# A change to a kernel

A Trainium2 kernel in raw Bass. Each change is traced through the code before it is run; then its result is given, and at the end why.

## The inputs

From the reference program:

~~~python
kernel_name = 'mk_xattn_ffn_d1_seqx_r4_1ec210'
~~~

The reference program's inputs, by name, type and shape:

~~~text
x: float32 [4, 512, 512]
ctx_512: float32 [4, 1601, 128]
L0_xattn_Wq: float32 [2048, 512]
L0_xattn_w_kc_q: float32 [16, 128, 384]
L0_xattn_w_kc_kv: float32 [16, 128, 128]
L0_xattn_W_qr: float32 [16, 384, 64]
L0_xattn_W_kr: float32 [16, 128, 64]
L0_xattn_Wo: float32 [512, 2048]
L0_ffn_router_w: float32 [512, 8]
L0_ffn_router_b: float32 [8]
L0_ffn_expert_w: float32 [8, 512, 512]
L0_ffn_expert_b: float32 [8, 512]
L0_ffn_proj_w: float32 [512, 512]
L0_ffn_proj_b: float32 [512]
L0_ffn_norm_w: float32 [512]
~~~

## The kernel

This version passes the check below. Parts that the changes do not touch are left out, as marked.

~~~python
from contextlib import ExitStack
import numpy as np
import concourse.bass as bass
from concourse import mybir
F32 = mybir.dt.float32
F32R = mybir.dt.float32r
U32 = mybir.dt.uint32
I32 = mybir.dt.int32
ACT = mybir.ActivationFunctionType
ALU = mybir.AluOpType
AX = mybir.AxisListType
P = 128
B, S, D = 4, 512, 512
L, C = 1601, 128
H, K, CQ, R = 16, 128, 384, 64
E = 8
LT = (L + P - 1) // P
LR = L - (LT - 1) * P
ST = S // P
KD = D // P
QT = CQ // P
CH = 402
CHUNKS = [(c * CH, min(CH, L + 1 - c * CH), min(CH, L - c * CH)) for c in range(4)]
GROUPS = [range(4 * g, min(4 * g + 4, LT)) for g in range(4)]
HW = S // 2
NT = B * ST
LN_EPS, RMS_EPS = 1e-5, 1e-6
WK = D + 2 * CQ
LK = L + 1
OUT_STAGE = (2, 2, 3, 3)
EARLY = {"ew": [P, E * KD, D], "pb": [P, D], "rw_in": [P, KD, E], "rb": [P, E], "iota": [P, P], "ids": [P, NT],
         "x8": [P, 8, D]}
# ... lines 33 to 38 stand in the diff
    def has(self, d):
        return self.h is None or 0 <= self.h + d < H
def heads_of(eng, b, step, first=True, last=True):
    n0 = b * H
    for h in range(H + 1):
# ... lines 44 to 49 left out
def build(nc, x, kv, w_first, w_keys, w_fold, router_w, router_b, expert_w, expert_b, proj_w,
          proj_b, norm_w, rope_q, rope_k, iota, out):
    with ExitStack() as ctx:
        sem = lambda name: ctx.enter_context(nc.semaphore(name))
        x1_dram = nc.dram_tensor("x1_scratch", (P, NT, D), F32).ap()
        fold_o = nc.dram_tensor("wo_scratch", (H, P, D), F32).ap()
        x1_stored = sem("x1_stored")
        with ExitStack() as mem:
            early = {name: mem.enter_context(nc.sbuf_tensor("early_" + name, shape, F32))
                     for name, shape in EARLY.items()}
        everyone = lambda v: v.rearrange("(a n) -> a n", a=1).broadcast_to([P, v.shape[0]])
        expert_inputs = [(early["x8"][:], x1_dram[:, 0:8, :]), (early["rw_in"][:], router_w),
                         (early["iota"][:], iota[:, 0:P]), (early["ids"][:], iota[:, P:P + NT]),
                         (early["rb"][:], everyone(router_b)), (early["pb"][:], everyone(proj_b))]
# ... lines 64 to 76 stand in the diff
    sb = lambda name, shape, dt=F32: mem.enter_context(nc.sbuf_tensor(name, shape, dt))
    pair = lambda name, shape: (sb(name + "_hi", shape, F32R), sb(name + "_lo", shape, F32R))
    over = lambda stack, name, shape: stack.enter_context(nc.sbuf_tensor(name, shape, F32))
    with ExitStack() as shared:
        kv_in = over(shared, "kv_in", [P, LT, C])
        trig_k = over(shared, "trig_k", [P, 2, LT, C // 2])
    xnT = pair("xnT", [P, KD, S])
    wq_hi = sb("wq_hi", [P, D], F32R)
    with ExitStack() as shared:
        wq_in = over(shared, "wq_in", [P, D])
# ... lines 87 to 95 left out
    with ExitStack() as shared:
        x_next = over(shared, "x_next", [P, ST, D])
        stats = over(shared, "stats", [P, ST, 6])
        mv = over(shared, "mv", [P, ST, 2])
        var, std, rstd = (over(shared, name, [P, ST]) for name in ("var", "std", "rstd"))
    with ExitStack() as shared:
        straight = over(shared, "straight", [P, QT, S])
# ... lines 103 to 106 left out
    with ExitStack() as shared:
        xn = [over(shared, f"xn{p}", [P, D]) for p in (0, 1)]
# ... lines 109 to 111 left out
    kr = [[sb(f"kr{two}_{p}", [P, LK], F32R) for p in (0, 1)] for two in (0, 1)]
# ... lines 113 to 124 left out
    with ExitStack() as shared:
        kv_r, kv_t = over(shared, "kv_r", [P, LT, C]), over(shared, "kv_t", [P, LT, C])
    eT = [pair(f"eT{f}", [P, LT, HW]) for f in (0, 1)]
    psum = lambda name, shape: mem.enter_context(nc.psum_tensor(name, shape, F32))
# ... lines 129 to 132 left out
    tables_in, kv_loaded, x_in = sem("tables_in"), sem("kv_loaded"), sem("x_in")
    rotary_in = sem("rotary_in")
    x1_loaded, wk_loaded, fold_loaded = sem("x1_loaded"), sem("wk_loaded"), sem("fold_loaded")
    made_o, copied_o, o_stored = sem("made_o"), sem("copied_o"), sem("o_stored")
    wk_hi, wk_lo = sem("wk_hi"), sem("wk_lo")
    kr_ready, kr_hi, kr_lo = sem("kr_ready"), sem("kr_hi"), sem("kr_lo")
    first_kr_hi, first_kr_lo = sem("first_kr_hi"), sem("first_kr_lo")
    a_placed, b_placed = sem("a_placed"), sem("b_placed")
    wq_loaded, wr_loaded, wo_loaded = sem("wq_loaded"), sem("wr_loaded"), sem("wo_loaded")
    ident_zero, ident_ready, pad_ready = sem("ident_zero"), sem("ident_ready"), sem("pad_ready")
    stat_made, var_ready, eps_added, std_ready, rstd_ready, xn_ready = (sem("stat_made"), sem("var_ready"),
        sem("eps_added"), sem("std_ready"), sem("rstd_ready"), sem("xn_ready"))
    kv_mult, kv_roped, kv_hi, kv_lo = sem("kv_mult"), sem("kv_roped"), sem("kv_hi"), sem("kv_lo")
    pro_turned, pro_hi, pro_lo = sem("pro_turned"), sem("pro_hi"), sem("pro_lo")
    wq_hi, wq_lo, wo_hi, wo_lo = sem("wq_hi"), sem("wq_lo"), sem("wo_hi"), sem("wo_lo")
    wr_hi, wr_lo = sem("wr_hi"), sem("wr_lo")
    scores_ready, max_part, nmax_ready = sem("scores_ready"), sem("max_part"), sem("nmax_ready")
    exp_done, sum_done, recip_done = sem("exp_done"), sem("sum_done"), sem("recip_done")
    e_turned, e_hi, e_lo = sem("e_turned"), sem("e_hi"), sem("e_lo")
    pv_done, ctx_hi, ctx_lo = sem("pv_done"), sem("ctx_hi"), sem("ctx_lo")
    qa_ready, qa_hi, qa_lo = sem("qa_ready"), sem("qa_hi"), sem("qa_lo")
    qb_ready, rope_mult, rope_sum = sem("qb_ready"), sem("rope_mult"), sem("rope_sum")
    rope_hi, rope_lo = sem("rope_hi"), sem("rope_lo")
    qc_ready, qc_hi, qc_lo = sem("qc_ready"), sem("qc_hi"), sem("qc_lo")
    op_ready, op_done = sem("op_ready"), sem("op_done")
    f32 = lambda ap: ap.bitcast(F32)
    with nc.Block() as block:
        @block.sync
        def _(sp):
# ... lines 162 to 171 left out
            def load_residual(b, first):
                if not first:
                    sp.wait_ge(x1_stored, b * 16)
# ... lines 175 to 197 left out
            def place_keys(n, two, p, i):
                lo, width, _ = CHUNKS[2 * p + i]
# ... lines 200 to 253 left out
        def _(pool):
# ... lines 255 to 269 left out
            def rope(n, m):
                pool.wait_ge(rope_mult, n * 3 + max(2, m + 1))
                nc.gpsimd.tensor_tensor(straight[:, m, :], straight[:, m, :], turned_q[:, m, :], ALU.add).then_inc(rope_sum, 1)
# ... lines 273 to 305 left out
        def _(pe):
# ... lines 307 to 310 left out
            def keys(n, p, c, bank):
                if c == 0:
                    pe.wait_ge(wk_lo, n + 1)
                lo, width, _ = CHUNKS[c]
                split_product(bank[:, 0:width], [w[:] for w in wk[p]], [k[:, lo:lo + width] for k in kvT],
                              True, True).then_inc(kr_ready, 1)
            def keys_between(at, i):
# ... lines 318 to 322 left out
                lo, width, _ = CHUNKS[2 * at.p + i]
# ... lines 324 to 349 left out
            def scores(at, t, c):
                lo, width, _ = CHUNKS[c]
# ... lines 352 to 364 left out
            def turn(n, h, t, g, added=None):
                if g < 3:
                    last_key = min((GROUPS[g][-1] + 1) * P, L)
                    pe.wait_ge(exp_done, n * 16 + (4 * t + -(-last_key // CH)))
                if not (h == 0 and t == 0 and g < 2):
                    pe.wait_ge(e_lo, n * 16 + (4 * t + g - 1))
                if added is not None:
                    pe.wait_ge(op_done, added)
                for i, lt in enumerate(GROUPS[g]):
                    rows = min(P, L - lt * P)
                    mm = nc.tensor.transpose(turn_bank[g % 2][0:rows, i, :], e32[:, lt * P:lt * P + rows], ident[:])
                mm.then_inc(e_turned, 1)
# ... lines 377 to 381 left out
            def context(n, half, part, first=False):
                out = ctx_bank[:, half * HW:(half + 1) * HW]
                if part == 0:
                    pe.wait_ge(e_lo, n * 16 + (8 * half + 8))
                    if not first:
                        pe.wait_ge(ctx_lo, n * 2 + half)
                kp, ep = ((0, 0), (0, 1), (1, 0))[part]
                for lt in range(LT):
                    rows = min(P, L - lt * P)
                    mm = nc.tensor.matmul(out, kvl[kp][0:rows, lt, :], eT[half][ep][0:rows, lt, :],
# ... lines 392 to 412 left out
            def head(at):
                n = at.n
                here, before, after, later = at.has(0), at.has(-1), at.has(1), at.has(2)
                def score(t, c):
                    if here:
                        scores(at, t, c)
                def turned(t, g):
                    if here:
                        turn(n, at.h, t, g, outputs_before(n, t + 1, g, before))
                def turned_before(g):
                    if before:
                        turn(n - 1, None, ST - 1, g, outputs_before(n, 0, g, at.has(-2)))
# ... lines 425 to 445 left out
                if at.fold and here and before:
# ... lines 447 to 475 left out
                if here:
# ... lines 477 to 484 left out
                if here:
# ... lines 486 to 538 left out
        def _(act):
            def hi(out, in_):
                return nc.scalar.activation(out, in_, ACT.Copy)
# ... lines 542 to 544 left out
            def turn_hi(n, h, t, g):
                act.wait_ge(e_turned, n * 16 + (4 * t + g + 1))
                half, k = t // 2, len(GROUPS[g])
                rows = P if g < 3 else LR
                if g == 0 and t % 2 == 0 and h != 0:
                    act.wait_ge(pv_done, n * 2 + (half - 1))
                hi(eT[half][0][0:rows, 4 * g:4 * g + k, (t % 2) * P:(t % 2 + 1) * P], turn_bank[g % 2][0:rows, 0:k, :]).then_inc(e_hi, 1)
# ... lines 552 to 559 left out
            def first_keys_hi(n, two, c, bank):
                act.wait_ge(kr_ready, n * 2 + (c + 1))
                lo, width, _ = CHUNKS[c]
# ... lines 563 to 578 left out
            def context_hi(n, half):
                act.wait_ge(pv_done, n * 2 + (half + 1))
                cols = slice(half * HW, (half + 1) * HW)
                hi(ctxT[0][:, cols], ctx_bank[:, cols]).then_inc(ctx_hi, 1)
            def head(at):
                n = at.n
                here, before, after, later = at.has(0), at.has(-1), at.has(1), at.has(2)
                def turned(t, g):
                    if here:
# ... lines 588 to 591 left out
                def exps(t):
                    if here:
# ... lines 594 to 596 left out
                        for c, (lo, _, width) in enumerate(CHUNKS):
# ... lines 598 to 666 left out
            def batch(b, first, last):
# ... lines 668 to 672 left out
                if not first:
                    act.wait_ge(op_done, n0 * 4)
                    act.dma_start(x1_dram[:, bass.ds(b * ST - ST, ST), :], x1[:]).then_inc(x1_stored, 16)
# ... lines 676 to 702 left out
            act.dma_start(x1_dram[:, B * ST - ST:B * ST, :], x1[:]).then_inc(x1_stored, 16)
        @block.vector
        def _(dve):
# ... lines 706 to 717 left out
            def turn_lo(n, t, g):
                dve.wait_ge(e_hi, n * 16 + (4 * t + g + 1))
                half, k = t // 2, len(GROUPS[g])
                rows = P if g < 3 else LR
                cols = slice((t % 2) * P, (t % 2 + 1) * P)
                low(eT[half][1][0:rows, 4 * g:4 * g + k, cols], turn_bank[g % 2][0:rows, 0:k, :],
                    eT[half][0][0:rows, 4 * g:4 * g + k, cols]).then_inc(e_lo, 1)
            def reciprocal(n, p):
                dve.wait_ge(exp_done, n * 16 + 16)
                nc.vector.tensor_reduce(rsum[:], sums[:, p], AX.X, ALU.add).then_inc(sum_done, 1)
                dve.wait_ge(sum_done, n + 1)
                nc.vector.reciprocal(recip[:, p], rsum[:]).then_inc(recip_done, 1)
            def first_keys_lo(n, b, two, c, bank):
                lo, width, _ = CHUNKS[c]
# ... lines 732 to 749 left out
            def context_lo(n, half):
                dve.wait_ge(ctx_hi, n * 2 + (half + 1))
                cols = slice(half * HW, (half + 1) * HW)
                low(ctxT[1][:, cols], ctx_bank[:, cols], ctxT[0][:, cols]).then_inc(ctx_lo, 1)
            def add_output(n, p, j, first):
# ... lines 755 to 760 left out
                nc.vector.scalar_tensor_tensor(x1[:, j, :], out, recip[:, p, j:j + 1], x1[:, j, :],
                                               ALU.mult, ALU.add).then_inc(op_done, 1)
            def norm_stats(b):
# ... lines 764 to 771 left out
                nc.vector.tensor_scalar(var[:], mv[:, :, 1], LN_EPS, None, ALU.add).then_inc(eps_added, 1)
# ... lines 773 to 793 left out
            def rope_keys_sums(b):
                dve.wait_ge(kv_mult, b * 3 + 3)
                nc.vector.tensor_tensor(kv_r[:, :, 0:hc], kv_r[:, :, 0:hc], kv_t[:, :, 0:hc], ALU.subtract).then_inc(kv_roped, 1)
                nc.vector.tensor_tensor(kv_r[:, :, hc:C], kv_r[:, :, hc:C], kv_t[:, :, hc:C], ALU.add).then_inc(kv_roped, 1)
            def head(at):
                n = at.n
                here, before, after, later = at.has(0), at.has(-1), at.has(1), at.has(2)
                def maximum(t, c):
                    if here:
                        dve.wait_ge(scores_ready, n * 16 + (4 * t + c + 1))
                        nc.vector.tensor_reduce(mx[:, c:c + 1], score_bank[:, c, 0:CHUNKS[c][2]], AX.X, ALU.max).then_inc(max_part, 1)
                def shift(t):
                    if here:
                        dve.wait_ge(max_part, n * 16 + (4 * t + 4))
                        nc.vector.tensor_reduce(nmax[:, at.p, t:t + 1], mx[:], AX.X, ALU.max, negate=True).then_inc(nmax_ready, 1)
                def turned(t, g):
                    if here:
# ... lines 811 to 902 left out
            def first_rope(n, m):
                dve.wait_ge(rope_mult, n * 3 + max(2, m + 1))
                nc.vector.tensor_tensor(straight[:, m, :], straight[:, m, :], turned_q[:, m, :], ALU.add).then_inc(rope_sum, 1)
# ... lines 906 to 937 left out
            dve.wait_ge(ident_ready, 1)
            pad_keys()
            norm_stats(0)
            norm(0, 0)
# ... lines 942 to 948 stand in the diff
    z_dram = nc.dram_tensor("z_scratch", (NT * P, D), F32).ap()
    h_dram = nc.dram_tensor("h_scratch", (TILES * P, D), F32).ap()
    ew_lo = sb("ew_lo", [P, E * KD, D], F32R)
    for name, shape in list(EARLY.items())[1:-1]:
# ... lines 953 to 965 stand in the diff
        pw_in = over(whole, "pw_in", [P, KD, D])
    pw_lo = sb("pw_lo", [P, KD, D], F32R)
    pw = (sb("pw_hi", [P, KD, D], F32R), pw_lo)
    whole_weights = lambda e: pw_in[:] if e == E else early["ew"][:, e * KD:(e + 1) * KD, :]
    split_weights = lambda e: tuple(w[:] for w in pw) if e == E else tuple(w[:, e * KD:(e + 1) * KD, :] for w in ew)
# ... lines 971 to 990 stand in the diff
        ("top1", "top2", "best", "gap", "ratio", "den", "w1", "w2"))
    rev, share, tiles_of, first_tile = (sb("r_" + name, [P, E]) for name in ("rev", "share", "tiles_of", "first_tile"))
    pos, lane_of, tile_of = (sb("r_" + name, [P, 2 * NT]) for name in ("pos", "lane_of", "tile_of"))
    tile_sum = sb("r_tile_sum", [P, TAU])
    expert_of = sb("r_expert_of", [P, TAU], I32)
    place_of = sb("r_place_of", [P, 2 * NT], U32)
    token_of = sb("r_token_of", [P, TAU], U32)
    spare = sb("r_spare", [P, 1])
    ss, ms, rms, rrms = (sb("y_" + name, [P, NT]) for name in ("ss", "ms", "rms", "rrms"))
    psum = lambda name, shape: mem.enter_context(nc.psum_tensor(name, shape, F32))
    hid_bank = [psum(f"hid_bank{i}", [P, D]) for i in range(4)]
    z_bank = [psum(f"z_bank{i}", [P, KD, P]) for i in (0, 1)]
    logit_bank, count_bank = psum("logit_bank", [P, NT, 2 * E]), psum("count_bank", [P, 512])
# ... lines 1004 to 1068 stand in the diff
            for i in range(3):
                sp.wait_ge(s[f"out_stored{i}"], 16 * len(range(i, NT, 3)))
        @block.gpsimd
        def _(pool):
            nc.gpsimd.memset(ident[:], 0.0).then_inc(s["tables_set"], 1)
            pool.wait_ge(s["tables_set"], 1)
            nc.gpsimd.affine_select(out=ident[:], in_=ident[:], compare_op=ALU.not_equal, fill=1.0, base=0,
                                    pattern=[[-1, P]], channel_multiplier=1).then_inc(s["tables_ready"], 1)
            nc.gpsimd.memset(ones[:], 1.0).then_inc(s["tables_set"], 1)
            pool.wait_ge(s["tables_set"], 2)
            nc.gpsimd.affine_select(out=earlier[:], in_=ones[:], compare_op=ALU.is_gt, fill=0.0, base=0,
# ... lines 1080 to 1131 stand in the diff
                nc.tensor.matmul(out_ap, w[0], xx[0], start=first, stop=False)
                nc.tensor.matmul(out_ap, w[0], xx[1], start=False, stop=False)
                return nc.tensor.matmul(out_ap, w[1], xx[0], start=False, stop=last)
            def turn(bank, src, done):
                for k in range(KD):
                    mm = nc.tensor.transpose(bank[:, k, :], src[:, k * P:(k + 1) * P], ident[:])
                mm.then_inc(done, 1)
# ... lines 1139 to 1142 left out
            def turn_z(n):
                pe.wait_ge(s["z_ready"], n + 1)
                if n >= 2:
                    pe.wait_ge(s["z_lo"], n - 1)
                turn(z_bank[n % 2], tile_at(n), s["z_turned"])
            def route(n):
                pe.wait_ge(s["z_lo"], n + 1)
                hi, lo = zT[n % 2]
                for k in range(KD):
                    nc.tensor.matmul(logit_bank[:, n, :], hi[:, k, :], rw[:, k].rearrange("p a e -> p (a e)"),
                                     start=k == 0, stop=False)
                    mm = nc.tensor.matmul(logit_bank[:, n, 0:E], lo[:, k, :], rw[:, k, 0, :],
                                          start=False, stop=k == KD - 1)
                mm.then_inc(s["routed"], 1)
# ... lines 1157 to 1164 left out
            pe.wait_ge(s["chosen"], 1)
            nc.tensor.matmul(before_bank, earlier[:], whole(either), start=True, stop=True)
            nc.tensor.matmul(total_bank, ones[:], whole(either), start=True, stop=True).then_inc(s["counted"], 1)
            for c in range(2 * NT // 4):
                pe.wait_ge(s["here_ready"], c + 1)
                for i in range(4):
                    j = 4 * c + i
                    mm = nc.tensor.matmul(token_bank, here[c % 2][:, i, :], token[:, j // NT, j % NT, :],
                                          start=j == 0, stop=j == 2 * NT - 1)
                mm.then_inc(s["here_used"], 1)
            def turn_rows(t):
# ... lines 1176 to 1178 left out
                turn(z_bank[t % 2], zin[t % 4], s["t_turned"])
            def hidden(t):
                e = pe.value_load(expert_of[0:1, t:t + 1], min_val=0, max_val=E - 1)
# ... lines 1182 to 1184 left out
                own = [w[:].rearrange("p (e k) d -> p e k d", e=E)[:, bass.ds(e, 1)].rearrange("p a k d -> p (a k) d") for w in ew]
                over_width(hid_bank[t % 4][:], zT[t % 2], lambda k: [w[:, k, :] for w in own], s["hid_ready"])
            pe.wait_ge(s["tiles_ready"], 1)
            pe.wait_ge(s["w_lo_dve"], len(OWN))
            pe.wait_ge(s["w_lo_pool"], E - len(OWN))
            turn_rows(0)
            for t in range(TILES):
                if t + 1 < TILES:
                    turn_rows(t + 1)
                hidden(t)
            def turn_comb(n):
# ... lines 1196 to 1202 stand in the diff
                    pe.wait_ge(s["y_ready"], n - 1)
                over_width(hid_bank[n % 2][:], zT[n % 2], lambda k: [t[:, k, :] for t in pw], s["projected"])
            pe.wait_ge(s["pw_lo"], 1)
            pe.wait_ge(s["hid_added"], TILES)
# ... lines 1207 to 1212 left out
        def _(act):
            def hi(out_ap, in_):
                return nc.scalar.activation(out_ap, in_, ACT.Copy)
            def z_root(g):
                act.wait_ge(s["z_var"], g + 1)
                four = slice(4 * g, 4 * g + 4)
                nc.scalar.activation(std[:, four], var[:, four], ACT.Sqrt).then_inc(s["z_std"], 1)
            def z_norm(n):
                act.wait_ge(s["z_bias"], n // 4 + 1)
                nc.scalar.activation(tile_at(n), tile_at(n), ACT.Identity, bias=shift[:, n:n + 1],
                                     scale=rstd[:, n:n + 1]).then_inc(s["z_ready"], 1)
            def z_high(n):
                act.wait_ge(s["z_turned"], n + 1)
                if n >= 2:
                    act.wait_ge(s["routed"], n - 1)
                hi(zT[n % 2][0][:], z_bank[n % 2][:]).then_inc(s["z_hi"], 1)
            def weights_high(e):
                act.wait_ge(weights_in[e], 16)
                hi(split_weights(e)[0], whole_weights(e)).then_inc(s["w_hi"], 1)
            act.wait_ge(experts_in, EARLY_DMAS)
# ... lines 1233 to 1237 left out
            for g in range(4):
                for i in range(4):
# ... lines 1240 to 1242 left out
                    if i == 1:
                        weights_high(SPLIT[2 * g])
                if g < 2:
                    z_root(g + 2)
                weights_high(SPLIT[2 * g + 1])
            act.wait_ge(s["gap_ready"], 1)
            nc.scalar.activation(ratio[:], gap[:], ACT.Exp).then_inc(s["ratio_ready"], 1)
            def rows_high(t):
# ... lines 1251 to 1253 left out
                hi(zT[t % 2][0][:], z_bank[t % 2][:]).then_inc(s["t_hi"], 1)
# ... lines 1255 to 1258 left out
            for t in range(TILES + 1):
                if t + 1 < TILES:
                    rows_high(t + 1)
                if t >= 1:
                    silu(t - 1)
                if t == 2:
# ... lines 1265 to 1272 stand in the diff
                    act.wait_ge(s["projected"], n - 1)
                hi(zT[n % 2][0][:], z_bank[n % 2][:]).then_inc(s["c_hi"], 1)
            def square(n):
                act.wait_ge(s["y_ready"], n + 1)
                nc.scalar.activation(hid_bank[2 + n % 2][:], y[n % 2][:], ACT.Square, accum_out=ss[:, n:n + 1]).then_inc(s["squared"], 1)
            def y_root(n):
                act.wait_ge(s["ms_ready"], n + 1)
                nc.scalar.activation(rms[:, n:n + 1], ms[:, n:n + 1], ACT.Sqrt).then_inc(s["rms_ready"], 1)
            act.wait_ge(s["weights_ready"], 1)
# ... lines 1282 to 1294 left out
        def _(dve):
# ... lines 1296 to 1298 left out
            def step(ins):
                steps[0] += 1
                ins.then_inc(s["dve_step"], 1)
                dve.wait_ge(s["dve_step"], steps[0])
            def z_stats(g):
# ... lines 1304 to 1310 stand in the diff
                nc.vector.memset(spare[:], 0.0)
                for n in range(4 * g, 4 * g + 3):
                    nc.vector.bn_aggr(mv[:, n, :], stats[:, n % 4, :])
                step(nc.vector.bn_aggr(mv[:, 4 * g + 3, :], stats[:, 3, :]))
                four = slice(4 * g, 4 * g + 4)
                nc.vector.tensor_scalar(var[:, four], mv[:, four, 1], LN_EPS, None, ALU.add).then_inc(s["z_var"], 1)
            def z_scale(g):
                four = slice(4 * g, 4 * g + 4)
                dve.wait_ge(s["z_std"], g + 1)
                step(nc.vector.reciprocal(rstd[:, four], std[:, four]))
                nc.vector.scalar_tensor_tensor(shift[:, four], mv[:, four, 0], -1.0, rstd[:, four], ALU.mult, ALU.mult).then_inc(s["z_bias"], 1)
            def z_low(n):
                dve.wait_ge(s["z_hi"], n + 1)
                low(zT[n % 2][1][:], z_bank[n % 2][:], zT[n % 2][0][:]).then_inc(s["z_lo"], 1)
            def weights_low(e):
                dve.wait_ge(s["w_hi"], SPLIT.index(e) + 1)
                low(split_weights(e)[1], whole_weights(e), split_weights(e)[0]).then_inc(s["w_lo_dve"], 1)
            dve.wait_ge(s["rw_hi"], 1)
            low(rw[:, :, 1, :], rw_in[:], rw[:, :, 0, :]).then_inc(s["rw_lo"], 1)
            nc.vector.tensor_scalar(rev[:], iota[:, 0:E], -1.0, float(E), ALU.mult, ALU.add)
# ... lines 1331 to 1334 left out
            for g in range(4):
# ... lines 1336 to 1340 left out
                if g < 3:
                    weights_low(OWN[g])
            def choose(k, left, top):
                step(nc.vector.tensor_reduce(top[:], left[:], AX.X, ALU.max))
                step(nc.vector.tensor_tensor(level[:], left[:], by_row(top[:], E), ALU.is_equal))
# ... lines 1346 to 1351 stand in the diff
            choose(0, logits, top1)
            step(nc.vector.scalar_tensor_tensor(rest[:], hot[:, 0].rearrange("p e n -> p n e"), -3e38, logits[:], ALU.mult, ALU.add))
            choose(1, rest, top2)
            nc.vector.tensor_tensor(whole(either), hot[:, 0].rearrange("p e n -> p (e n)"), hot[:, 1].rearrange("p e n -> p (e n)"), ALU.add).then_inc(s["chosen"], 1)
            nc.vector.tensor_tensor(gap[:], top2[:], top1[:], ALU.subtract).then_inc(s["gap_ready"], 1)
            step(nc.vector.tensor_scalar(chain[:], by_expert(iota[:, 0:NT], E), 0.0, None, ALU.is_gt))
            dve.wait_ge(s["counted"], 1)
            step(nc.vector.tensor_tensor_scan(whole(reach), whole(chain), total_bank, 0.0, ALU.mult, ALU.add))
            step(nc.vector.tensor_scalar(share[:], reach[:, :, NT - 1], 1.0 / P, None, ALU.mult))
            step(nc.vector.tensor_tensor(over_tile[:], by_row(share[:], NT), by_expert(iota[:, 0:NT], E), ALU.is_gt))
# ... lines 1362 to 1370 stand in the diff
            for k in (0, 1):
                step(nc.vector.tensor_tensor(placed[:, k], hot[:, k], offset[:], ALU.mult))
            step(nc.vector.tensor_reduce(pos[:].rearrange("p (k n) -> p k n", k=2), placed[:].rearrange("p k e n -> p k n e"), AX.X, ALU.add))
            step(nc.vector.tensor_scalar(tile_of[:], pos[:], 1.0 / P, -(P - 1.0) / (2 * P), ALU.mult, ALU.add))
            step(nc.vector.tensor_scalar(tile_of[:], tile_of[:], ROUND, None, ALU.add))
            step(nc.vector.tensor_scalar(tile_of[:], tile_of[:], ROUND, None, ALU.subtract))
            step(nc.vector.scalar_tensor_tensor(lane_of[:], tile_of[:], -float(P), pos[:], ALU.mult, ALU.add))
            def lanes(c):
                if c >= 2:
# ... lines 1380 to 1400 stand in the diff
            def bias(t):
                e = dve.value_load(expert_of[0:1, t:t + 1], min_val=0, max_val=E - 1)
                dve.wait_ge(s["hid_ready"], t + 1)
                if t >= 3:
                    dve.wait_ge(s[f"h_stored{t % 3}"], 16 * (t // 3))
                nc.vector.tensor_tensor(h[t % 3][:], hid_bank[t % 4][:], eb[:, bass.ds(e, 1), :].rearrange("p a d -> p (a d)"),
                                        ALU.add).then_inc(s["hid_added"], 1)
            dve.wait_ge(s["tiles_ready"], 1)
            rows_low(0)
            for t in range(TILES + 1):
                if t + 1 < TILES:
                    rows_low(t + 1)
                if t == 1:
                    dve.wait_ge(s["eb_in"], 16 * E)
                if t >= 1:
                    bias(t - 1)
                if t == 4:
                    dve.wait_ge(s["pw_hi"], 1)
# ... lines 1419 to 1434 stand in the diff
                nc.vector.tensor_scalar(ms[:, n:n + 1], ss[:, n:n + 1], 1.0 / D, RMS_EPS, ALU.mult, ALU.add).then_inc(s["ms_ready"], 1)
            def finish(n):
# ... lines 1437 to 1442 stand in the diff
            comb_low(0)
            for n in range(NT + 1):
                if n >= 1:
                    add_residual(n - 1)
# ... lines 1447 to 1458 left out
def _layout(inputs):
# ... lines 1460 to 1478 left out
    ew = a["L0_ffn_expert_w"].reshape(E, KD, P, D).transpose(0, 2, 1, 3)
    pw = a["L0_ffn_proj_w"].reshape(KD, P, D).transpose(1, 0, 2)
    rw = a["L0_ffn_router_w"].reshape(KD, P, E).transpose(1, 0, 2)
    iota = np.concatenate([np.broadcast_to(np.arange(P), (P, P)), np.arange(NT * P).reshape(NT, P).T], axis=1).astype(np.float32)
    return {"x": a["x"], "kv": a["ctx_512"], "w_first": w_first, "w_keys": w_keys, "w_fold": w_fold,
            "router_w": rw, "router_b": a["L0_ffn_router_b"], "expert_w": ew, "expert_b": a["L0_ffn_expert_b"],
            "proj_w": pw, "proj_b": a["L0_ffn_proj_b"], "norm_w": a["L0_ffn_norm_w"],
            "rope_q": rope_q.astype(np.float32), "rope_k": rope_k.astype(np.float32), "iota": iota}
# ... lines 1487 to 1496 left out
~~~

## The check

Each version is built for the chip and then run in the instruction-level simulator with its race detector on. The run must end, and the outputs must be finite and agree with the reference within bounds. A version can fail by a data race, a semaphore race, a deadlock, NaN or inf, wrong values, a read of memory that it has not written, or a refusal by the build. The simulator fills memory that was never written with NaN and refuses most reads of bytes that still belong to an earlier tile.

## Change 1, to the kernel above

~~~diff
--- before.py
+++ after.py
@@ -33,6 +33,7 @@
 TILES = (2 * NT * P + E * (P - 1)) // P
 TAU = TILES + 1
 ROUND = 1.5 * 2.0 ** 23
+SPLIT = (3, 0, 4, 1, 5, 2, 6, 7)
 class Place:
     def __init__(self, h, n, b, made, p, two, fold, next_batch=None):
         self.h, self.n, self.b, self.made, self.p, self.two, self.fold, self.next_batch = h, n, b, made, p, two, fold, next_batch
@@ -64,13 +65,13 @@
         experts_in = sem("experts_in")
         weights_in = [sem(f"expert_weights_in{e}") for e in range(E)]
         expert_inputs = [(place, src, experts_in) for place, src in expert_inputs]
-        for e in (3, 0, 4, 1, 5, 2, 6, 7):
+        for e in SPLIT[:4]:
             expert_inputs.append((early["ew"][:, e * KD:(e + 1) * KD, :], expert_w[e], weights_in[e]))
         with ExitStack() as mem:
             attention(nc, mem, sem, x, kv, w_first, w_keys, w_fold, fold_o, rope_q, rope_k, x1_dram, x1_stored,
                       expert_inputs)
         with ExitStack() as mem:
-            experts(nc, mem, sem, x1_dram, x1_stored, early, experts_in, weights_in, proj_w, expert_b,
+            experts(nc, mem, sem, x1_dram, x1_stored, early, experts_in, weights_in, expert_w, proj_w, expert_b,
                     everyone(norm_w), out)
 def attention(nc, mem, sem, x, kv, w_first, w_keys, w_fold, fold_o, rope_q, rope_k, x1_dram, x1_stored,
               expert_inputs):
@@ -942,7 +943,7 @@
             norm(0, 1)
             rope_keys_products(0, True)
             batches(dve, batch)
-def experts(nc, mem, sem, x1_dram, x1_stored, early, experts_in, weights_in, proj_w, expert_b, norm_w, out):
+def experts(nc, mem, sem, x1_dram, x1_stored, early, experts_in, weights_in, expert_w, proj_w, expert_b, norm_w, out):
     sb = lambda name, shape, dt=F32: mem.enter_context(nc.sbuf_tensor(name, shape, dt))
     pair = lambda name, shape: (sb(name + "_hi", shape, F32R), sb(name + "_lo", shape, F32R))
     over = lambda stack, name, shape, dt=F32: stack.enter_context(nc.sbuf_tensor(name, shape, dt))
@@ -953,13 +954,19 @@
         sb("kept_" + name, shape)
     with ExitStack() as shared:
         over(shared, "kept_x8", EARLY["x8"])
-    zin = [sb(f"zin{i}", [P, D]) for i in range(4)]
     with ExitStack() as shared:
         token = over(shared, "token", [P, 2, NT, TAU], F32R)
+        here = [over(shared, f"here{i}", [P, 4, P], F32R) for i in (0, 1)]
+        logits, level, rest = (over(shared, name, [P, NT, E]) for name in ("logits", "level", "rest"))
+        hot = over(shared, "hot", [P, 2, E, NT])
+        either, reach, offset = (over(shared, name, [P, E, NT]) for name in ("either", "reach", "offset"))
+        placed = over(shared, "placed", [P, 2, E, NT])
+        below = over(shared, "below", [P, TAU, E])
+    zin = [sb(f"zin{i}", [P, D]) for i in range(4)]
     h = [sb(f"h{i}", [P, D]) for i in range(3)]
     x_res = [sb("x_res0", [P, D])]
     with ExitStack() as shared:
-        rows = [[over(shared, f"rows{k}_{i}", [P, D]) for k in (0, 1)] for i in range(3)]
+        rows = [[over(shared, f"rows{k}_{i}", [P, D]) for k in (0, 1)] for i in range(5)]
         y = [over(shared, f"y{i}", [P, D]) for i in (0, 1)]
     ew = (sb("ew_hi", [P, E * KD, D], F32R), ew_lo)
     with ExitStack() as whole:
@@ -971,20 +978,14 @@
     rw = sb("rw", [P, KD, 2, E], F32R)
     zT = [pair(f"zT{p}", [P, KD, P]) for p in (0, 1)]
     with ExitStack() as shared:
-        here = [over(shared, f"here{i}", [P, 4, P], F32R) for i in (0, 1)]
-        logits, level, rest = (over(shared, name, [P, NT, E]) for name in ("logits", "level", "rest"))
-        hot = over(shared, "hot", [P, 2, E, NT])
-        either, reach, offset = (over(shared, name, [P, E, NT]) for name in ("either", "reach", "offset"))
-        placed = over(shared, "placed", [P, 2, E, NT])
-        below = over(shared, "below", [P, TAU, E])
-        over_tile = over(shared, "over_tile", [P, E, NT])
+        x8_late = over(shared, "x8_late", [P, 8, D])
     eb = sb("eb", [P, E, D])
     pb, rb, rw_in, iota, ids, x8 = (early[name] for name in ("pb", "rb", "rw_in", "iota", "ids", "x8"))
     nw = sb("nw", [P, D])
     z_plus = [sb(f"z_plus{i}", [P, D]) for i in range(3)]
     x_res += [sb(f"x_res{i}", [P, D]) for i in (1, 2)]
     ident, earlier, ones = sb("ident2", [P, P]), sb("earlier", [P, P]), sb("ones", [P, P])
-    chain = sb("chain", [P, E, NT])
+    chain, over_tile = sb("chain", [P, E, NT]), sb("over_tile", [P, E, NT])
     stats, mv = sb("z_stats", [P, 4, 6]), sb("z_mv", [P, NT, 2])
     var, std, rstd, shift = (sb("z_" + name, [P, NT]) for name in ("var", "std", "rstd", "shift"))
     top1, top2, best, gap, ratio, den, w1, w2 = (sb("r_" + name, [P, NT]) for name in
@@ -1004,65 +1005,74 @@
     before_bank, total_bank = count_bank[:, 0:P], count_bank[:, P:2 * P]
     token_bank = count_bank[:, 2 * P:2 * P + TAU]
     names = """pw_in nw_in w_hi w_lo_dve w_lo_pool pw_hi pw_lo rw_hi rw_lo tables_set tables_ready
-        half_in2 half_in3 z_var z_std z_bias z_ready z_stored z_turned z_hi z_lo plus_ready
-        plus_stored0 plus_stored1 routed dve_step gap_ready ratio_ready weights_ready chosen counted
+        late_in2 late_in3 z_var z_std z_bias z_ready z_stored0 z_stored1 z_turned z_hi z_lo plus_ready
+        z_back0 z_back1 plus_stored0 plus_stored1 routed dve_step gap_ready ratio_ready weights_ready chosen counted
         tiles_ready places_ready here_ready here_used tokens_ready eb_in
         zin_in0 zin_in1 zin_in2 zin_in3 t_turned t_hi t_lo hid_ready hid_added h_ready
-        h_stored0 h_stored1 h_stored2 rows_in0 rows_in1 rows_in2 scaled comb_ready c_turned c_hi c_lo projected
-        plus_in0 plus_in1 plus_in2 res_in0 res_in1 res_in2 y_ready squared ms_ready rms_ready
-        fin_ready out_ready out_stored0 out_stored1 out_stored2""".split()
+        h_stored0 h_stored1 h_stored2 rows_in0 rows_in1 rows_in2 rows_in3 rows_in4 scaled comb_ready c_turned c_hi c_lo projected
+        res_in0 res_in1 res_in2 y_ready squared ms_ready rms_ready
+        fin_ready pool_out dve_out out_stored0 out_stored1 out_stored2""".split()
     s = {name: sem("x_" + name) for name in names}
     EARLY_DMAS = 16 * 6
     f32 = lambda ap: ap.bitcast(F32)
-    SPLIT = (3, 0, 4, 1, 5, 2, 6, 7)
     OWN = (0, 1, 2)
-    half = lambda g: x8[:, g % 2 * 4:g % 2 * 4 + 4, :]
-    tile_at = lambda n: x8[:, n % 8, :]
+    four_of = lambda g: (x8 if g < 2 else x8_late)[:, g % 2 * 4:g % 2 * 4 + 4, :]
+    tile_at = lambda n: four_of(n // 4)[:, n % 4, :]
     whole = lambda t: t[:].rearrange("p e n -> p (e n)")
     by_expert = lambda v, k: v.rearrange("p (o e) -> p o e", o=1).broadcast_to([P, k, v.shape[1]])
     by_row = lambda v, k: v.rearrange("p (n o) -> p n o", o=1).broadcast_to([P, v.shape[1], k])
+    added = lambda n: ("dve_out", n // 3 + 1) if n % 3 == 2 else ("pool_out", n - n // 3 + 1)
     out_rows = out.rearrange("b s d -> (b s) d").rearrange("(n p) d -> p n d", p=P)
     z_rows = z_dram.rearrange("(n p) d -> p n d", p=P)
     with nc.Block() as block:
         @block.sync
         def _(sp):
             sp.wait_ge(x1_stored, 16 * B)
+            for g in (2, 3):
+                sp.dma_start(four_of(g), x1_dram[:, 4 * g:4 * g + 4, :]).then_inc(s[f"late_in{g}"], 16)
+            for e in SPLIT[4:]:
+                sp.dma_start(whole_weights(e), expert_w[e]).then_inc(weights_in[e], 16)
             sp.dma_start(pw_in[:], proj_w).then_inc(s["pw_in"], 16)
             sp.dma_start(nw[:], norm_w).then_inc(s["nw_in"], 16)
-            def store_plus(n):
-                sp.wait_ge(s["plus_ready"], n + 1)
-                sp.dma_start(plus_dram[:, n, :], z_plus[n % 2][:]).then_inc(s[f"plus_stored{n % 2}"], 16)
             plus_dram = nc.dram_tensor("plus_scratch", (P, NT, D), F32).ap()
             for g in range(4):
                 sp.wait_ge(s["z_ready"], 4 * g + 4)
-                sp.dma_start(z_rows[:, 4 * g:4 * g + 4, :], half(g)).then_inc(s["z_stored"], 16)
-                for n in range(4 * g, 4 * g + 4):
-                    store_plus(n)
-                if g < 2:
-                    sp.wait_ge(s["z_stored"], 16 * g + 16)
-                    sp.wait_ge(s["z_turned"], 4 * g + 4)
-                    sp.dma_start(half(g), x1_dram[:, 4 * g + 8:4 * g + 12, :]).then_inc(s[f"half_in{g + 2}"], 16)
-            sp.wait_ge(s["here_used"], 2 * NT // 4)
-            sp.wait_ge(s["places_ready"], 1)
+                sp.dma_start(z_rows[:, 4 * g:4 * g + 4, :], four_of(g)).then_inc(s[f"z_stored{g // 2}"], 16)
+            sp.wait_ge(s["z_stored1"], 16 * 2)
+            sp.wait_ge(s["z_turned"], NT)
             for e in range(E):
                 sp.dma_start(eb[:, e, :], expert_b[e].rearrange("(a n) -> a n", a=1).broadcast_to([P, D])).then_inc(s["eb_in"], 16)
             def load_residual(n):
                 if n >= 3:
                     sp.wait_ge(s["y_ready"], n - 2)
-                sp.dma_start(z_plus[n % 3][:], plus_dram[:, n, :]).then_inc(s[f"plus_in{n % 3}"], 16)
+                sp.dma_start(z_plus[n % 3][:], plus_dram[:, n, :]).then_inc(s[f"res_in{n % 3}"], 16)
                 if n >= 3:
                     sp.wait_ge(s[f"out_stored{n % 3}"], 16 * (n // 3))
                 sp.dma_start(x_res[n % 3][:], x1_dram[:, n, :]).then_inc(s[f"res_in{n % 3}"], 16)
+            def fetch_normed(n):
+                if n >= 2:
+                    sp.wait_ge(s[f"plus_stored{n % 2}"], 16 * (n // 2))
+                sp.dma_start(z_plus[n % 2][:], z_rows[:, n, :]).then_inc(s[f"z_back{n % 2}"], 16)
+            def store_plus(n):
+                sp.wait_ge(s["plus_ready"], n + 1)
+                sp.dma_start(plus_dram[:, n, :], z_plus[n % 2][:]).then_inc(s[f"plus_stored{n % 2}"], 16)
             for t in range(TILES):
                 sp.wait_ge(s["h_ready"], t + 1)
                 sp.dma_start(h_dram[t * P:(t + 1) * P, :], h[t % 3][:]).then_inc(s[f"h_stored{t % 3}"], 16)
-                if t == 4:
-                    for p in (0, 1):
-                        sp.wait_ge(s[f"plus_stored{p}"], 16 * (NT // 2))
+                if t % 2 == 0 and t // 2 < NT:
+                    if t >= 2:
+                        store_plus(t // 2 - 1)
+                    fetch_normed(t // 2)
+                if t == 2 * NT:
+                    store_plus(NT - 1)
+                if t == TILES - 4:
+                    for i in (0, 1):
+                        sp.wait_ge(s[f"plus_stored{i}"], 16 * (NT // 2))
                     for n in range(3):
                         load_residual(n)
             for n in range(NT):
-                sp.wait_ge(s["out_ready"], n + 1)
+                name, count = added(n)
+                sp.wait_ge(s[name], count)
                 sp.dma_start(out_rows[:, n, :], x_res[n % 3][:]).then_inc(s[f"out_stored{n % 3}"], 16)
                 if n + 3 < NT:
                     load_residual(n + 3)
@@ -1080,52 +1090,49 @@
                                     pattern=[[1, P]], channel_multiplier=-1).then_inc(s["tables_ready"], 1)
             pool.wait_ge(experts_in, EARLY_DMAS)
             def plus(n):
-                pool.wait_ge(s["z_ready"], n + 1)
-                if n >= 2:
-                    pool.wait_ge(s[f"plus_stored{n % 2}"], 16 * (n // 2))
-                nc.gpsimd.tensor_tensor(z_plus[n % 2][:], tile_at(n), pb[:], ALU.add).then_inc(s["plus_ready"], 1)
+                pool.wait_ge(s[f"z_back{n % 2}"], 16 * (n // 2 + 1))
+                nc.gpsimd.tensor_tensor(z_plus[n % 2][:], z_plus[n % 2][:], pb[:], ALU.add).then_inc(s["plus_ready"], 1)
             def weights_low(e):
                 pool.wait_ge(s["w_hi"], SPLIT.index(e) + 1)
                 hi, lo = split_weights(e)
                 nc.gpsimd.tensor_tensor(lo, whole_weights(e), f32(hi), ALU.subtract).then_inc(s["w_lo_pool"], 1)
-            shared = [e for e in SPLIT if e not in OWN]
-            for g in range(4):
-                weights_low(shared[g])
-                for n in range(4 * g, 4 * g + 4):
-                    plus(n)
-            for e in shared[4:]:
-                weights_low(e)
+            for e in SPLIT:
+                if e not in OWN:
+                    weights_low(e)
             def gather(t):
                 if t >= 4:
                     pool.wait_ge(s["t_turned"], t - 3)
                 nc.gpsimd.indirect_dma_start(zin[t % 4][:], None, z_dram, bass.IndirectOffsetOnAxis(ap=token_of[:, t:t + 1], axis=0)
                                              ).then_inc(s[f"zin_in{t % 4}"], 16)
-            pool.wait_ge(s["z_stored"], 16 * 4)
-            pool.wait_ge(s["plus_ready"], NT)
+            for i in (0, 1):
+                pool.wait_ge(s[f"z_stored{i}"], 16 * 2)
             pool.wait_ge(s["z_turned"], NT)
             pool.wait_ge(s["tokens_ready"], 1)
             for t in range(TILES):
                 gather(t)
+                if t % 2 == 0 and 6 <= t < 6 + 2 * NT:
+                    plus(t // 2 - 3)
             def fetch(n):
-                if n >= 3:
-                    pool.wait_ge(s["c_turned"], n - 2)
+                if n >= 5:
+                    pool.wait_ge(s["c_turned"], n - 4)
                 for k in (0, 1):
-                    nc.gpsimd.indirect_dma_start(rows[n % 3][k][:], None, h_dram,
+                    nc.gpsimd.indirect_dma_start(rows[n % 5][k][:], None, h_dram,
                                                  bass.IndirectOffsetOnAxis(ap=place_of[:, k * NT + n:k * NT + n + 1], axis=0)
-                                                 ).then_inc(s[f"rows_in{n % 3}"], 16)
+                                                 ).then_inc(s[f"rows_in{n % 5}"], 16)
             def residual(n):
                 pool.wait_ge(s["fin_ready"], n + 1)
-                pool.wait_ge(s[f"res_in{n % 3}"], 16 * (n // 3 + 1))
-                nc.gpsimd.tensor_tensor(x_res[n % 3][:], y[n % 2][:], x_res[n % 3][:], ALU.add).then_inc(s["out_ready"], 1)
+                pool.wait_ge(s[f"res_in{n % 3}"], 32 * (n // 3 + 1))
+                nc.gpsimd.tensor_tensor(x_res[n % 3][:], y[n % 2][:], x_res[n % 3][:], ALU.add).then_inc(s["pool_out"], 1)
             pool.wait_ge(s["hid_ready"], TILES)
             for i in range(3):
                 pool.wait_ge(s[f"h_stored{i}"], 16 * len(range(i, TILES, 3)))
-            for n in range(3):
+            for n in range(5):
                 fetch(n)
             for n in range(NT):
-                if n + 3 < NT:
-                    fetch(n + 3)
-                residual(n)
+                if n + 5 < NT:
+                    fetch(n + 5)
+                if n % 3 != 2:
+                    residual(n)
         @block.tensor
         def _(pe):
             def split_product(out_ap, w, xx, first, last):
@@ -1196,7 +1203,7 @@
                 pe.wait_ge(s["comb_ready"], n + 1)
                 if n >= 2:
                     pe.wait_ge(s["c_lo"], n - 1)
-                turn(z_bank[n % 2], rows[n % 3][0], s["c_turned"])
+                turn(z_bank[n % 2], rows[n % 5][0], s["c_turned"])
             def project(n):
                 pe.wait_ge(s["c_lo"], n + 1)
                 if n >= 2:
@@ -1265,8 +1272,8 @@
                     act.wait_ge(s["pw_in"], 16)
                     hi(pw[0][:], pw_in[:]).then_inc(s["pw_hi"], 1)
             def scale_rows(n):
-                act.wait_ge(s[f"rows_in{n % 3}"], 32 * (n // 3 + 1))
-                nc.scalar.activation(rows[n % 3][0][:], rows[n % 3][0][:], ACT.Copy, scale=w1[:, n:n + 1]).then_inc(s["scaled"], 1)
+                act.wait_ge(s[f"rows_in{n % 5}"], 32 * (n // 5 + 1))
+                nc.scalar.activation(rows[n % 5][0][:], rows[n % 5][0][:], ACT.Copy, scale=w1[:, n:n + 1]).then_inc(s["scaled"], 1)
             def comb_high(n):
                 act.wait_ge(s["c_turned"], n + 1)
                 if n >= 2:
@@ -1304,7 +1311,7 @@
                 if g < 2:
                     dve.wait_ge(experts_in, EARLY_DMAS)
                 else:
-                    dve.wait_ge(s[f"half_in{g}"], 16)
+                    dve.wait_ge(s[f"late_in{g}"], 16)
                 for i in range(3):
                     nc.vector.bn_stats(stats[:, i, :], tile_at(4 * g + i))
                 step(nc.vector.bn_stats(stats[:, 3, :], tile_at(4 * g + 3)))
@@ -1346,6 +1353,7 @@
                 step(nc.vector.tensor_tensor(level[:], level[:], by_expert(rev[:], NT), ALU.mult))
                 step(nc.vector.tensor_reduce(best[:], level[:], AX.X, ALU.max))
                 step(nc.vector.tensor_tensor(hot[:, k].rearrange("p e n -> p n e"), level[:], by_row(best[:], E), ALU.is_equal))
+            dve.wait_ge(s["z_stored0"], 16 * 2)
             dve.wait_ge(s["routed"], NT)
             step(nc.vector.tensor_tensor(logits[:], logit_bank[:, :, E:2 * E], by_expert(rb[:], NT), ALU.add))
             step(nc.vector.tensor_tensor(logits[:], logit_bank[:, :, 0:E], logits[:], ALU.add))
@@ -1362,9 +1370,6 @@
             step(nc.vector.tensor_reduce(tiles_of[:], over_tile[:], AX.X, ALU.add))
             step(nc.vector.tensor_tensor_scan(first_tile[:], ones[:, 0:E], tiles_of[:], 0.0, ALU.mult, ALU.add))
             step(nc.vector.tensor_tensor(first_tile[:], first_tile[:], tiles_of[:], ALU.subtract))
-            step(nc.vector.tensor_tensor(below[:], by_expert(first_tile[:], TAU), by_row(iota[:, 0:TAU], E), ALU.is_le))
-            step(nc.vector.tensor_reduce(tile_sum[:], below[:], AX.X, ALU.add))
-            nc.vector.tensor_scalar(expert_of[:], tile_sum[:], -1.0, None, ALU.add).then_inc(s["tiles_ready"], 1)
             step(nc.vector.tensor_tensor(whole(offset), whole(reach), total_bank, ALU.subtract))
             step(nc.vector.tensor_tensor(whole(offset), whole(offset), before_bank, ALU.add))
             step(nc.vector.scalar_tensor_tensor(offset[:], by_row(first_tile[:], NT), float(P), offset[:], ALU.mult, ALU.add))
@@ -1380,21 +1385,22 @@
                     dve.wait_ge(s["here_used"], c - 1)
                 nc.vector.tensor_tensor(here[c % 2][:], by_expert(iota[:], 4), by_row(lane_of[:, 4 * c:4 * c + 4], P),
                                         ALU.is_equal).then_inc(s["here_ready"], 1)
-            dve.wait_ge(s["z_stored"], 16 * 4)
-            dve.wait_ge(s["plus_ready"], NT)
             for k in (0, 1):
                 step(nc.vector.tensor_tensor(token[:, k], by_expert(iota[:, 0:TAU], NT), by_row(tile_of[:, k * NT:(k + 1) * NT], TAU), ALU.is_equal))
             for k in (0, 1):
                 step(nc.vector.tensor_tensor(token[:, k], f32(token[:, k]), by_row(ids[:], TAU), ALU.mult))
             for c in range(2 * NT // 4):
                 lanes(c)
+            dve.wait_ge(s["here_used"], 2 * NT // 4)
+            nc.vector.tensor_copy(token_of[:], token_bank).then_inc(s["tokens_ready"], 1)
+            step(nc.vector.tensor_tensor(below[:], by_expert(first_tile[:], TAU), by_row(iota[:, 0:TAU], E), ALU.is_le))
+            step(nc.vector.tensor_reduce(tile_sum[:], below[:], AX.X, ALU.add))
+            nc.vector.tensor_scalar(expert_of[:], tile_sum[:], -1.0, None, ALU.add).then_inc(s["tiles_ready"], 1)
             nc.vector.tensor_copy(place_of[:], pos[:]).then_inc(s["places_ready"], 1)
             dve.wait_ge(s["ratio_ready"], 1)
             step(nc.vector.tensor_scalar(den[:], ratio[:], 1.0, None, ALU.add))
             step(nc.vector.reciprocal(w1[:], den[:]))
             nc.vector.tensor_tensor(w2[:], ratio[:], w1[:], ALU.mult).then_inc(s["weights_ready"], 1)
-            dve.wait_ge(s["here_used"], 2 * NT // 4)
-            nc.vector.tensor_copy(token_of[:], token_bank).then_inc(s["tokens_ready"], 1)
             def rows_low(t):
                 dve.wait_ge(s["t_hi"], t + 1)
                 low(zT[t % 2][1][:], z_bank[t % 2][:], zT[t % 2][0][:]).then_inc(s["t_lo"], 1)
@@ -1419,16 +1425,17 @@
                     low(pw[1][:], pw_in[:], pw[0][:]).then_inc(s["pw_lo"], 1)
             def combine(n):
                 dve.wait_ge(s["scaled"], n + 1)
-                nc.vector.scalar_tensor_tensor(rows[n % 3][0][:], rows[n % 3][1][:], w2[:, n:n + 1], rows[n % 3][0][:],
+                nc.vector.scalar_tensor_tensor(rows[n % 5][0][:], rows[n % 5][1][:], w2[:, n:n + 1], rows[n % 5][0][:],
                                                ALU.mult, ALU.add).then_inc(s["comb_ready"], 1)
             def comb_low(n):
                 dve.wait_ge(s["c_hi"], n + 1)
                 low(zT[n % 2][1][:], z_bank[n % 2][:], zT[n % 2][0][:]).then_inc(s["c_lo"], 1)
             def add_residual(n):
                 dve.wait_ge(s["projected"], n + 1)
-                dve.wait_ge(s[f"plus_in{n % 3}"], 16 * (n // 3 + 1))
+                dve.wait_ge(s[f"res_in{n % 3}"], 32 * (n // 3 + 1))
                 if n >= 2:
-                    dve.wait_ge(s["out_ready"], n - 1)
+                    name, count = added(n - 2)
+                    dve.wait_ge(s[name], count)
                 nc.vector.tensor_tensor(y[n % 2][:], hid_bank[n % 2][:], z_plus[n % 3][:], ALU.add).then_inc(s["y_ready"], 1)
             def mean_square(n):
                 dve.wait_ge(s["squared"], n + 1)
@@ -1437,6 +1444,10 @@
                 dve.wait_ge(s["rms_ready"], n + 1)
                 step(nc.vector.reciprocal(rrms[:, n:n + 1], rms[:, n:n + 1]))
                 nc.vector.scalar_tensor_tensor(y[n % 2][:], y[n % 2][:], rrms[:, n:n + 1], nw[:], ALU.mult, ALU.mult).then_inc(s["fin_ready"], 1)
+                if n % 3 == 2:
+                    dve.wait_ge(s["fin_ready"], n + 1)
+                    dve.wait_ge(s[f"res_in{n % 3}"], 32 * (n // 3 + 1))
+                    nc.vector.tensor_tensor(x_res[n % 3][:], y[n % 2][:], x_res[n % 3][:], ALU.add).then_inc(s["dve_out"], 1)
             dve.wait_ge(s["nw_in"], 16)
             combine(0)
             combine(1)
~~~

### Trace

**Step 1, the hunks in order.**
- `SPLIT` becomes global. Expert loads handed to attention shrink to `SPLIT[:4]`, and `experts` gains `expert_w`.
- Memory: `zin` moves after the overlaid stack. `here`, `logits`, `level`, `rest`, `hot`, `either`, `reach`, `offset`, `placed` and `below` join `token` there. `rows` has five pairs. `x8_late` lies under `eb`, and `over_tile` gets its own bytes.
- Semaphores: `late_in2/3`, `z_stored0/1`, `z_back0/1`, `rows_in3/4`, `pool_out`, `dve_out` arrive. `half_in`, `plus_in`, `out_ready` and the single `z_stored` go.
- Sync: late loads up front, four z stores, `fetch_normed`/`store_plus` inside the tile loop, residual loads at `t == TILES - 4`.
- GpSimd: `plus` works in place inside the gather loop, `fetch` is five deep, `residual` skips n%3==2.
- Tensor and Scalar: indices modulo 5.
- Vector: new `z_stored0` wait, the `expert_of` block moved later, two waits dropped, the residual add inside `finish`.

**Step 2, space.** Bytes per partition: `ew_lo` 65536; kept tensors 2048+128+32+512+64 = 2784; `zin`, `h`, `x_res0` 16384; `ew_hi` 65536; `pw` 16384; `rw` 256; `zT` 8192; `eb` 16384; `nw` 2048; `z_plus` 6144; `x_res1,2` 4096; three tables 1536; `chain`+`over_tile` 1024; small statistics and routing tensors about 2400. The sum is about 208704 against about 212,800 (about 208 KiB usable in the Trainium skill's page "SBUF — State Buffer"). Growth is only the 512 bytes of `over_tile`. It fits.

**Step 3, do the scratch tensors destroy x8?** `kept_x8` is released, so its 16384 bytes lie under this stack. Offsets: `token` 0–5119, `here` 5120–9215, `logits` 9216, `level` 9728, `rest` 10240, `hot` 10752, `either` 11776, `reach` 12288, `offset` 12800, `placed` 13312, `below` 14336–15615. Everything stays inside 16384. The first write is `logits`, after `dve.wait_ge(s["z_stored0"], 16 * 2)` and `routed` at 16. The first closes the stores of groups 0 and 1; the second closes the transposes. The old `plus` read of `tile_at(n)` is gone, so no GpSimd reader remains.

**Step 4, do zin and h destroy scratch still in use?** `zin` covers 0–8191. `gather(0)` waits for `tokens_ready`, whose copy follows `here_used` at 8, so `token` and `here` are finished. `below` is computed after `tokens_ready`, but it sits at 14336, under `x_res[0]`, which is loaded only at t=35. `h0` is 8192–10239, `h1` to 12287, `h2` to 14335. Vector writes them in `bias`, after its own stepped uses; `either` was read by Tensor before `counted`, which Vector waited for. No overlap in time.

**Step 5, x8_late and eb.** Both are 16384 bytes. The loads follow `x1_stored` at 64. Vector waits for `late_in2/3` before `bn_stats`. The `eb` loads wait for `z_stored1` 32 and `z_turned` 16. Scalar's in-place normalisation precedes `z_ready`, which precedes the stores. Closed.

**Step 6, late weights.** Experts 5, 2, 6, 7 go to `whole_weights(e)`, the address of `ew_lo`; each has its own `weights_in[e]`, and `weights_high` waits 16. Vector or GpSimd then overwrites those bytes only after `w_hi`. GpSimd's order 3, 4, 5, 6, 7 waits 1, 3, 5, 7, 8, as Scalar produces them, giving 5 `w_lo_pool`. The attention code that issues the shortened list is left out.

**Step 7, does the plus loop deadlock?** TILES = 5112//128 = 39. Sync t=0: `fetch_normed(0)`. t=2: h2 is stored, then `store_plus(0)` waits for `plus(0)`, which comes after `gather(6)`. That needs `t_turned` 3, i.e. `turn_rows(2)`. Bias 3, 4 and 5 need the stores of h0, h1, h2, all issued already. At t=2k in general, `store_plus(k-1)` needs `gather(2k+4)`, so `turn_rows(2k)`, which depends on tiles already stored. In the other direction, `plus(k-1)` needs `fetch_normed(k-1)` at t=2k-2, whose h needs only gathers already issued. Last trips: `fetch_normed(15)` at t=30, `plus(15)` at t=36, `store_plus(15)` at t=32, needing `gather(36)` and `t_turned` 33, which is `turn_rows(32)`. No cycle.

**Step 8, ordering of those transfers.** `fetch_normed(0)` reads z rows of group 0, yet Sync waits only for `z_stored1`. Is that read ordered? Sync also waited for `h_ready`, whose chain runs through `hid_added` on Vector, which had waited for `z_stored0`. Reuse of `z_plus[n%2]` waits for `plus_stored`; at t=35 both reach 128 before `load_residual` reads `plus_dram` and overwrites `z_plus`. `z_back` thresholds 16*(n//2+1) never have two loads in flight.

**Step 9, shared res_in.** Two DMAs feed each counter, and every wait is for the full 32*(n//3+1), never half. The next pair's first load waits for `y_ready` n-2, after `add_residual(n-3)` waited for the full previous count. So a new increment cannot fill an old threshold.

**Step 10, removed places_ready wait.** GpSimd's `fetch` reads `place_of`. The copy now follows `expert_of` on Vector, with `bias` later. GpSimd waits for all `h_stored`, reached through `h_ready` and `hid_added` from later Vector instructions. The Trainium skill's PSUM page calls VectorE's queue strict FIFO, and earlier `bn_aggr` results rely on a later one's increment likewise. `tiles_ready` still precedes every `value_load`.

**Step 11, rows modulo 5.** `rows` plus `y` take 24576 bytes under `ew_hi`; the first fetch waits for `hid_ready` 39, when Tensor has finished with the weights. `fetch(n+5)` waits for `c_turned` n+1, so the transpose of n has read the slot and `combine(n)` preceded it. The count equals the former `fetch(n+3)` wait, so progress is not altered. Thresholds 32*(n//5+1) match two DMAs per use.

**Step 12, split residual.** `added`: n=0→pool 1, 1→pool 2, 2→dve 1, 3→pool 3, 4→pool 4, 6→pool 5, 15→pool 11. GpSimd emits 0, 1, 3, 4, 6…, matching. Vector's add waits for its own `fin_ready` and for `res_in`. `add_residual(n)` waits for `added(n-2)`, protecting `y`. Its new need for the x_res load depends on out n-3 being stored, hence on `finish(n-3)`, older than the n-2 completion required anyway. The middle of Vector's last loop is left out, but the old `out_ready` wait demanded the same order.

**Step 13, token bank.** `total_bank` and `before_bank` are read in stepped instructions before `lanes(0)`; Tensor writes `token_bank` only after `here_ready`, and the copy follows `here_used` 8. No bank conflict arises.

**Step 14, forecast.** No fault was found. The riskiest new access is the scratch laid over x8, closed by `dve.wait_ge(s["z_stored0"], 16 * 2)` together with `routed`. Next is the indirectly ordered read of z rows, closed through `h_ready`. The remaining risk lies in the unseen attention loader and omitted lines. The version is expected to pass.

Verdict before the run: it passes the check (chance of passing: 85 in 100).

### Result

The version passed the check. It also gave the right result on a Trainium2 chip.

## Why change 1 passed

A near version failed with a semaphore race:

~~~text
SemaphoreRace: DVE (I-33710) waits for semaphore $196 x_z_stored >= 32, which can be met by SP (I-29568) (incremented it to 16), SP (I-29570) (incremented it to 32) and also by SP (I-29572) (incremented it to 48), SP (I-29574) (incremented it to 64): on hardware the wait may pass after either.
~~~

From that version to this one:

~~~diff
--- before.py
+++ after.py
@@ -1006,5 +1006,5 @@
     token_bank = count_bank[:, 2 * P:2 * P + TAU]
     names = """pw_in nw_in w_hi w_lo_dve w_lo_pool pw_hi pw_lo rw_hi rw_lo tables_set tables_ready
-        late_in2 late_in3 z_var z_std z_bias z_ready z_stored z_turned z_hi z_lo plus_ready
+        late_in2 late_in3 z_var z_std z_bias z_ready z_stored0 z_stored1 z_turned z_hi z_lo plus_ready
         z_back0 z_back1 plus_stored0 plus_stored1 routed dve_step gap_ready ratio_ready weights_ready chosen counted
         tiles_ready places_ready here_ready here_used tokens_ready eb_in
@@ -1038,6 +1038,6 @@
             for g in range(4):
                 sp.wait_ge(s["z_ready"], 4 * g + 4)
-                sp.dma_start(z_rows[:, 4 * g:4 * g + 4, :], four_of(g)).then_inc(s["z_stored"], 16)
-            sp.wait_ge(s["z_stored"], 16 * 4)
+                sp.dma_start(z_rows[:, 4 * g:4 * g + 4, :], four_of(g)).then_inc(s[f"z_stored{g // 2}"], 16)
+            sp.wait_ge(s["z_stored1"], 16 * 2)
             sp.wait_ge(s["z_turned"], NT)
             for e in range(E):
@@ -1105,5 +1105,6 @@
                 nc.gpsimd.indirect_dma_start(zin[t % 4][:], None, z_dram, bass.IndirectOffsetOnAxis(ap=token_of[:, t:t + 1], axis=0)
                                              ).then_inc(s[f"zin_in{t % 4}"], 16)
-            pool.wait_ge(s["z_stored"], 16 * 4)
+            for i in (0, 1):
+                pool.wait_ge(s[f"z_stored{i}"], 16 * 2)
             pool.wait_ge(s["z_turned"], NT)
             pool.wait_ge(s["tokens_ready"], 1)
@@ -1353,5 +1354,5 @@
                 step(nc.vector.tensor_reduce(best[:], level[:], AX.X, ALU.max))
                 step(nc.vector.tensor_tensor(hot[:, k].rearrange("p e n -> p n e"), level[:], by_row(best[:], E), ALU.is_equal))
-            dve.wait_ge(s["z_stored"], 16 * 2)
+            dve.wait_ge(s["z_stored0"], 16 * 2)
             dve.wait_ge(s["routed"], NT)
             step(nc.vector.tensor_tensor(logits[:], logit_bank[:, :, E:2 * E], by_expert(rb[:], NT), ALU.add))
~~~

The weakest spot is the Vector wait that opens the scratch laid over `x8`. `logits`, `hot`, `placed` and the rest occupy the bytes that the stores of groups 0 and 1 read through `four_of(g)`, so Vector must know that those two stores have finished.

All four stores may be in flight together: Sync waits only for `z_ready` between them.

The near version counted all four on `z_stored`. The message says that the wait `x_z_stored >= 32` can be met by increments to 16 and 32 and also by those to 48 and 64, from four SP instructions. The Trainium skill's DMA page gives the reason: the engines of one DMA finish independently, so two DMAs in flight on one semaphore can fill a threshold before the earlier one has fully landed. Parts of groups 2 and 3 could therefore release the wait while `x8` is still being read.

Here `then_inc(s[f"z_stored{g // 2}"], 16)` sends only groups 0 and 1 to `z_stored0`. Its full total is 32, and `dve.wait_ge(s["z_stored0"], 16 * 2)` waits for exactly that. Sync waits for all 32 of `z_stored1`, and GpSimd for 32 of each. The rule comes from the message and that page.

The trace in hindsight. Step 3 decided the case: it put the scratch inside the 16384 bytes of `x8` and closed it with `z_stored0` at 32 and `routed` at 16. It did not ask why the counter is split, or whether the stores of groups 2 and 3 could fill that 32. That is the near version's fault, and the like question was asked only of `z_back`, in step 8, and of `res_in`, in step 9.

Recounted and holding: 208704 bytes with the small tensors estimated, `below` ending at 15615, 39 tiles, `plus(15)` at t=36, `pool_out` reaching 11.

The pass settles, for this build and run, the doubts about the unseen attention loader in step 6 and Vector's partly unseen last loop in step 12.

To carry over. When a wait is moved to cover only the first of several DMAs that may be in flight together on one semaphore, check that the threshold is the full total of everything that can have incremented it by then, leaving out increments that are ordered after the ones the wait counts. If it is not, the covered group needs its own semaphore, or the other increments must be ordered after the wait or after the counted ones.
